# Selective-scan image network with convolution, attention and fp8 feed-forward stages

A Trainium2 kernel in Tile, and a series of changes to it. Each change is traced through the code, then its result is given.

The kernel runs two selective-scan layers over four images; each phase is one layer of one image, with 4 * 7 * 2 * 4 = 224 rounds. In a round the vector engine scans three channel groups, the scalar engine makes the decays, GpSimd multiplies the states by C, and `add_up` sums over the states on the tensor engine. Beside each phase a chain of `load`, `middle` or `tail` generators is stepped in C and F turns. `overlap` keeps up to three parts live, tries the oldest first, and lets a part step only if the PSUM banks held afterwards are at most `BANKS` = 2. Parts share 13 `w` slots and two `ps` banks, and `tc.manual_schedule` keeps the four compute engines in written order.

## The inputs

The reference program's inputs, by name, type and shape:

~~~text
x: float32 [4, 56, 56, 96]
L0_conv_norm_w: float32 [96]
L0_conv_norm_b: float32 [96]
L0_conv_in_w: float32 [384, 96]
L0_conv_out_w: float32 [96, 192]
L0_conv_ssm_dtw: float32 [4, 192, 12]
L0_conv_ssm_dtb: float32 [4, 192]
L0_conv_ssm_xw: float32 [4, 44, 192]
L0_conv_ssm_Alog: float32 [4, 192, 16]
L0_conv_ssm_D: float32 [4, 192]
L0_conv_dir_w: float32 [4]
L0_conv_norm2_w: float32 [96]
L0_conv_norm2_b: float32 [96]
L0_conv_ffn_w1: float32 [384, 96]
L0_conv_ffn_b1: float32 [384]
L0_conv_ffn_w2: float32 [96, 384]
L0_conv_ffn_b2: float32 [96]
L1_conv_dw_w: float32 [96, 1, 3, 3]
L1_conv_dw_b: float32 [96]
L1_conv_bn1_g: float32 [96]
L1_conv_bn1_b: float32 [96]
L1_conv_bn1_m: float32 [96]
L1_conv_bn1_v: float32 [96]
L1_conv_pw_w: float32 [96, 96]
L1_conv_pw_b: float32 [96]
L1_conv_bn2_g: float32 [96]
L1_conv_bn2_b: float32 [96]
L1_conv_bn2_m: float32 [96]
L1_conv_bn2_v: float32 [96]
L1_conv_ln_g: float32 [96]
L1_conv_ln_b: float32 [96]
L1_conv_in_proj_w: float32 [384, 96]
L1_conv_conv_w: float32 [192, 1, 3, 3]
L1_conv_conv_b: float32 [192]
L1_conv_x_proj_w: float32 [4, 38, 192]
L1_conv_dt_w: float32 [4, 192, 6]
L1_conv_dt_b: float32 [4, 192]
L1_conv_A_logs: float32 [768, 16]
L1_conv_Ds: float32 [768]
L1_conv_out_norm_g: float32 [192]
L1_conv_out_norm_b: float32 [192]
L1_conv_out_proj_w: float32 [96, 192]
L1_conv_fus_w: float32 [96, 192]
L1_conv_fus_b: float32 [96]
L1_conv_fus_ln_g: float32 [96]
L1_conv_fus_ln_b: float32 [96]
L2_attn_Wqkv: float32 [96, 288]
L2_attn_bqkv: float32 [288]
L2_attn_Wff: float32 [96, 96]
L2_attn_bff: float32 [96]
L2_ffn_W1: float32 [384, 96]
L2_ffn_b1: float32 [384]
L2_ffn_W2: float32 [96, 384]
L2_ffn_b2: float32 [96]
L3_attn_Wqkv: float32 [96, 288]
L3_attn_bqkv: float32 [288]
L3_attn_Wff: float32 [96, 96]
L3_attn_bff: float32 [96]
L3_ffn_W1: float32 [384, 96]
L3_ffn_b1: float32 [384]
L3_ffn_W2: float32 [96, 384]
L3_ffn_b2: float32 [96]
~~~

## The kernel

This version passes the check below. Parts that the changes do not touch are left out, as marked.

~~~python
from contextlib import ExitStack
from itertools import chain
import numpy as np
import concourse.bass as bass
import concourse.tile as tile
from concourse import mybir
from concourse._compat import with_exitstack
from concourse.masks import make_identity
F32 = mybir.dt.float32
F16 = mybir.dt.float16
BF16 = mybir.dt.bfloat16
F8 = mybir.dt.float8e5
AF = mybir.ActivationFunctionType
ALU = mybir.AluOpType
AX = mybir.AxisListType
NB = 4
HS = 56
L = HS * HS
C = 96
DI = 192
NS = 16
NE = 2
NG = 3
NQ = 4
NT = 112
CW = 448
CR = CW // HS
NCW = L // CW
CS = 448
NCS = L // CS
RANK = (12, 6)
NW = 13
NWIN = 3
OWN = (4, 5)
FULL = 4 * NCS * NE * NQ - 13
TURNS = (150, 150, 150, 150, 150, 220, 220, 220)
BANKS = 2
DEPTH = 3
ORDER = ((0, 0), (0, 1), (1, 0), (1, 1))
WD = NE * 128 + C + NE + NE * NQ * NG
class Cols:
    def __init__(self, rows):
        self.rows, self.parts, self.at, self.n = rows, [], {}, 0
    def add(self, name, a):
        a = np.asarray(a)
        a = a.reshape(a.shape[0], -1)
        if a.shape[0] < self.rows:
            a = np.concatenate([a, np.zeros((self.rows - a.shape[0], a.shape[1]), a.dtype)], 0)
        self.at[name] = (self.n, a.shape[1])
        self.parts.append(a)
        self.n += a.shape[1]
    def array(self):
        return np.ascontiguousarray(np.concatenate(self.parts, 1))
def _in_blocks(w):
    u, z = w[..., :DI], w[..., DI:]
    return np.concatenate([u[..., :128], z[..., :128], u[..., 128:], z[..., 128:]], -1)
# ... lines 57 to 131 left out
class Net:
    def __init__(self, ctx, tc, aps, at, out):
        self.tc, self.nc, self.aps, self.at, self.out = tc, tc.nc, aps, at, out
        pool = lambda name, **kw: ctx.enter_context(tc.tile_pool(name=name, **kw))
        self.const = pool("const", bufs=1)
        self.big = pool("big", bufs=1)
        self.psum = pool("psum", bufs=1, space=bass.MemoryType.PSUM)
        self.dram = pool("dram", bufs=1, space=bass.MemoryType.DRAM)
        self.setup()
        self.dg = None
        self.U = [self.big.tile([C, L], F32, name=f"U{e}") for e in range(NE)]
        self.Y = [self.big.tile([C, L], F32, name=f"Y{e}") for e in range(NE)]
        self.sp = pool("scan", bufs=2)
        self.wp = pool("work", bufs=2)
        d = lambda name, *shape: [self.dram.tile(list(shape), F32, name=f"{name}{i}") for i in range(NB)]
        self.xd, self.xrd = d("x", C, L), d("xr", C, L)
        self.ud, self.zd, self.yd, self.md = d("u", DI, L), d("z", DI, L), d("y", DI, L), d("m", DI, L)
    def ps(self):
        return self.psum.tile([128, 512], F32, tag="ps", name="ps", bufs=BANKS)
    def w(self, rows=128):
        return self.wp.tile([128, CW], F32, tag="w", name="w", bufs=NW)[:rows]
    def par(self, group, name):
        a, n = self.at[group][name]
        return self.tiles[group][:, a : a + n]
    def fold(self, name, w, g=None):
        nc = self.nc
        n = w.shape[1]
        o = self.const.tile([C, n], F32, name=name)
        if g is not None:
            nc.vector.tensor_scalar_mul(o, w, g)
            w = o
        ps = self.ps()
        nc.tensor.matmul(ps[:C, :n], self.avg96, w, start=True, stop=True)
        nc.vector.tensor_tensor(o, w, ps[:C, :n], ALU.subtract)
        return o
    def fold_bias(self, name, w, b, extra=None):
        nc = self.nc
        o = self.const.tile([128, 3], F32, name=name)
        ps = self.ps()
        for m in range(3):
            nc.tensor.matmul(ps[:, m : m + 1], w[:, 128 * m : 128 * m + 128], b, start=True, stop=True)
        if extra is None:
            nc.vector.tensor_copy(o, ps[:, :3])
        else:
            nc.vector.tensor_tensor(o, ps[:, :3], extra, ALU.add)
        return o
    def small(self, name, rows, cols, *terms):
        nc = self.nc
        o = self.const.tile([rows, cols], F32, name=name)
        ps = self.ps()
        for i, (a, b) in enumerate(terms):
            nc.tensor.matmul(ps[:rows, :cols], a, b, start=i == 0, stop=i == len(terms) - 1)
        nc.vector.tensor_copy(o, ps[:rows, :cols])
        return o
    def setup(self):
# ... lines 187 to 189 left out
        for g in ("c96", "c128", "w128"):
            t = const.tile(list(self.aps[g].shape), F32, name=g)
            nc.scalar.dma_start(t, self.aps[g])
            self.tiles[g] = t
        self.qkv = const.tile([C + 1, 2, 3 * C], F32, name="qkv")
        for n in range(2):
            nc.scalar.dma_start(self.qkv[C : C + 1, n, :], self.aps["bqkv"][n : n + 1, :])
        self.ident = const.tile([128, 128], F32, name="ident")
        make_identity(nc, self.ident)
        self.four = const.tile([128, 32], F32, name="four")
        nc.vector.tensor_reduce(self.four, self.ident.rearrange("p (s d) -> p d s", s=4), AX.X, ALU.add)
        self.sel = const.tile([128, NQ, 128], F32, name="sel")
# ... lines 202 to 206 left out
        self.avg96 = const.tile([C, C], F32, name="avg96")
        nc.vector.memset(self.avg96, 1.0 / C)
        self.cen96 = const.tile([C, C], F32, name="cen96")
        nc.vector.tensor_tensor(self.cen96, self.ident[:C, :C], self.avg96, ALU.subtract)
        self.avg192 = const.tile([128, 1], F32, name="avg192")
        nc.vector.memset(self.avg192, 1.0 / DI)
        self.neg192 = const.tile([128, 128], F32, name="neg192")
        nc.vector.memset(self.neg192, -1.0 / DI)
        self.cen192 = const.tile([128, 128], F32, name="cen192")
        nc.vector.tensor_tensor(self.cen192, self.ident, self.neg192, ALU.add)
        self.power = const.tile([128, 4], F32, name="power")
        nc.vector.memset(self.power, -0.5)
        self.eps = {}
        for e in (1e-5, 1e-6):
            self.eps[e] = const.tile([128, 1], F32, name=f"eps{int(1e6 * e + 0.5)}")
            nc.vector.memset(self.eps[e], e)
        self.mask = const.tile([C, 6, 16], F32, name="mask")
        nc.gpsimd.memset(self.mask, 16.0**-0.5)
        nc.gpsimd.affine_select(
            out=self.mask, in_=self.mask, compare_op=ALU.is_ge, fill=0.0, base=0,
            pattern=[[-16, 6], [0, 16]], channel_multiplier=1,
        )
        nc.gpsimd.affine_select(
            out=self.mask, in_=self.mask, compare_op=ALU.is_ge, fill=0.0, base=15,
            pattern=[[16, 6], [0, 16]], channel_multiplier=-1,
        )
        w = const.tile([128, 4], F32, name="wts")
        m = const.tile([128, 1], F32, name="wmax")
# ... lines 235 to 239 left out
        nc.vector.reciprocal(m, m)
        nc.vector.tensor_scalar(w, w, m, None, ALU.mult)
        self.cscale = const.tile([128, 4], F32, name="cscale")
        nc.vector.memset(self.cscale, 1.0)
        nc.vector.tensor_copy(self.cscale[:NS], w[:NS])
        self.skip = []
        for l in range(2):
            dv = par("c128", f"{l}D")[:C].rearrange("p (e k) -> p e k", e=NE)
            s = const.tile([C, NE], F32, name=f"dsum{l}")
            if l == 0:
                dw = const.tile([C, NE, 4], F32, name="dw")
                nc.vector.tensor_tensor(dw, dv, w[:C].unsqueeze(1).to_broadcast([C, NE, 4]), ALU.mult)
                dv = dw
            nc.vector.tensor_reduce(s, dv, AX.X, ALU.add)
            g = const.tile([C, NE, C], F32, name=f"skip{l}")
# ... lines 255 to 258 left out
        for n, bias in (("bn1", "1dw_b"), ("bn2", "1pw_b")):
            s = const.tile([C, 1], F32, name=n + "s")
            t = const.tile([C, 1], F32, name=n + "t")
            nc.scalar.activation(s, par("c96", f"1{n}_v"), AF.Sqrt, bias=self.eps[1e-5][:C])
            nc.vector.reciprocal(s, s)
            nc.vector.tensor_tensor(s, s, par("c96", f"1{n}_g"), ALU.mult)
            nc.vector.tensor_tensor(t, par("c96", bias), par("c96", f"1{n}_m"), ALU.subtract)
            nc.vector.tensor_tensor(t, t, s, ALU.mult)
            nc.vector.tensor_tensor(t, t, par("c96", f"1{n}_b"), ALU.add)
            bn[n] = (s, t)
        self.bn1 = bn["bn1"]
        self.w1q = const.tile([C, 2, 3, 128], F8, name="w1q")
        self.w2q = const.tile([128, 2, 3, C], F8, name="w2q")
        self.b1q = const.tile([128, 2, 3], F32, name="b1q")
        self.b2q = const.tile([C, 2], F32, name="b2q")
        with tc.tile_pool(name="stage", bufs=1) as st:
            t = st.tile([C, 2, 3, 128], F32, name="q96")
            nc.scalar.dma_start(t.rearrange("p l m f -> p (l m f)"), self.aps["q96"])
            nc.vector.tensor_copy(self.w1q, t, saturate=False)
            t = st.tile([128, 2, 3, C], F32, name="q128")
            nc.scalar.dma_start(t.rearrange("p l m f -> p (l m f)"), self.aps["q128"])
            nc.vector.tensor_copy(self.w2q, t, saturate=False)
            for n, l in enumerate("23"):
                t = st.tile([128, 3], F8, name="b1s")
                nc.vector.tensor_copy(t, par("c128", l + "b1"), saturate=False)
                nc.vector.tensor_copy(self.b1q[:, n, :], t)
                t = st.tile([C, 1], F8, name="b2s")
                nc.vector.tensor_copy(t, par("c96", l + "b2"), saturate=False)
                nc.vector.tensor_copy(self.b2q[:, n : n + 1], t)
            t = st.tile(list(self.aps["w96"].shape), F32, name="w96")
# ... lines 289 to 301 left out
            self.wff = const.tile([C, 2, C], F32, name="wff")
            self.wqt = const.tile([C, 2, C], F32, name="wqt")
            for n, l in enumerate("23"):
                f = st.tile([C, 3 * C], F32, name="qkvf")
                w = par("w96", l + "qkv")
                ps = self.ps()
                nc.tensor.matmul(ps[:C, : 3 * C], self.avg96, w, start=True, stop=True)
                nc.vector.tensor_tensor(self.qkv[:C, n], w, ps[:C, : 3 * C], ALU.subtract)
                ps = self.ps()
# ... lines 311 to 314 left out
            t = st.tile([C, C], F32, name="pws")
# ... lines 316 to 321 left out
            for n, s in (("a", slice(0, 128)), ("b", slice(128, DI))):
                rows = s.stop - s.start
                y = self.small("wy" + n, rows, C, (out[:, s], par("w96", "1fb")))
                for l, p in ((self.wyg, "1g"), (self.wyb, "1b")):
                    t = const.tile([rows, C], F32, name="w" + p + n)
                    nc.vector.tensor_scalar_mul(t, y, par("c128", p + n)[:rows])
                    l.append(t)
    def in_order(self, a, orient, lo, n):
        a = a.rearrange("p (h w) -> p w h" if orient else "p (h w) -> p h w", w=HS)
        return a[:, lo // HS : (lo + n) // HS, :]
    def pp(self):
        return self.psum.tile([128, 512], F32, tag="pp", name="pp", bufs=1)[:, :CS]
    def project_step(self, ch):
        ch.ps = self.pp()
        for e in range(NE):
            self.nc.tensor.matmul(
                ch.ps.rearrange("p (a b) -> p a b", b=HS), ch.par.wx[:, e],
                self.in_order(self.U[e], ch.orient, ch.c * CS, CS), start=e == 0, stop=e == NE - 1,
            )
    def parameters(self, ch):
# ... lines 342 to 347 left out
        if ch.step == 0:
            self.p = p = Step()
            wd = sp.tile([128, WD], F32, name="wd")
# ... lines 351 to 357 left out
            p.na = sp.tile([128, NE, NQ, NG], F32, name="na")
            p.carry = sp.tile([128, NE, NQ, NG], F32, name="carry")
        ch.par = self.p
    def rows(self, ch):
        nc, sp, p = self.nc, self.sp, ch.par
        if ch.step == 0:
            na = p.na.rearrange("p e q g -> p (e q g)")
            nc.scalar.activation(na, p.alog, AF.Exp)
            nc.vector.tensor_scalar_mul(na, na, -1.0)
        ch.cf = sp.tile([128, CS], F32, name="cf")
        if ch.l == 0:
            nc.scalar.activation(ch.cf, ch.ps, AF.Copy, scale=self.cscale[:, ch.k : ch.k + 1])
        else:
            nc.scalar.copy(ch.cf, ch.ps)
    def step_sizes(self, ch):
        nc = self.nc
        ch.cd = self.dram.tile([2 * NS, CS], F32, tag="cd", name="cd", bufs=3)
        nc.sync.dma_start(ch.cd, ch.cf[: 2 * NS])
        self.step_size(ch, 0)
    def step_size(self, ch, e):
        rows = slice(64 * e + 32, 64 * e + 32 + RANK[ch.l])
        ch.ps = self.pp()[:C]
        self.nc.tensor.matmul(ch.ps, ch.par.wt[rows], ch.cf[rows], start=True, stop=True)
    def softplus(self, ch):
        for e in range(NE):
            if e:
                self.step_size(ch, e)
            dt = self.sp.tile([C, CS], F32, name="dtc")
            self.nc.scalar.activation(dt, ch.ps, AF.Softplus, bias=ch.par.dtb[:, e : e + 1])
            ch.dtc.append(dt)
    def times_u(self, ch, e):
        du = self.sp.tile([C, CS], F32, name="duc")
        self.nc.gpsimd.tensor_tensor(
            du.rearrange("p (a b) -> p a b", b=HS),
            ch.dtc[e].rearrange("p (a b) -> p a b", b=HS),
            self.in_order(self.U[e], ch.orient, ch.c * CS, CS),
            ALU.mult,
        )
        ch.duc.append(du)
    def park(self, l, t):
        d = self.dram.tile([C, CS], F32, tag="dd", name="dd", bufs=8)
        self.nc.sync.dma_start(d, t)
        l.append(d)
    def spread(self, l, d, name):
        t = self.sp.tile([128, NG, CS], F32, name=name)
        for s in range(4):
            self.nc.sync.dma_start(t[32 * s : 32 * s + 32], d.rearrange("(g d) t -> d g t", d=32))
        l.append(t)
    def fetch(self, ch, q):
        t = self.sp.tile([128, 2, CS], F32, name="cb", bufs=6)
        rows = ch.cd.rearrange("(k n) t -> n k t", k=2)
        for s in range(4):
            self.nc.sync.dma_start(t[32 * s : 32 * s + 32], rows[q + 4 * s].partition_broadcast(32))
        ch.cb.append(t)
    def prepare(self, ch, follow, r):
        if r == 0:
            self.spread(ch.du, ch.dud[1], "du")
            self.spread(ch.dt, ch.dtd[1], "dt")
            self.fetch(ch, 3)
        if follow is None:
            return
        if r == 0:
# ... lines 420 to 437 left out
    def prepare_ahead(self, far, r):
        if far is not None:
            if r == 5:
                self.parameters(far)
            elif r == 7:
                self.project_step(far)
    def spread_b(self, ch, q):
        ps = self.psum.tile([128, 512], F32, tag="b", name="b", bufs=1)[:, :CS]
        self.nc.tensor.matmul(ps, self.sel[:, q], ch.cf, start=True, stop=True)
        return ps
    def scans(self):
        nc, sp = self.nc, self.sp
        chunks = []
        for l in range(2):
            for i in range(NB):
                for n, (orient, rev) in enumerate(ORDER):
                    for step in range(NCS):
# ... lines 455 to 457 left out
                        ch.c = NCS - 1 - step if rev else step
                        ch.first = n == 0 and step == 0
                        ch.skip = n == 0
                        ch.last = n == 3 and step == NCS - 1
                        for n_ in ("dt", "du", "cb", "dtc", "duc", "dtd", "dud"):
                            setattr(ch, n_, [])
# ... lines 464 to 474 left out
        def decay(n, g):
            ch, e, q = rounds[n]
            da = self.psum.tile([128, 512], F32, tag="da", name="da", bufs=3)[:, :CS]
            nc.scalar.activation(da, ch.dt[e][:, g], AF.Exp, scale=ch.par.na[:, e, q, g : g + 1])
            return da
        def begin(n):
            ch, e, q = rounds[n]
            b = self.spread_b(ch, q)
            v = sp.tile([128, NG, CS], F32, name="v", bufs=3)
            ahead = NQ * e + q not in OWN
            if ahead:
                nc.gpsimd.tensor_tensor(v[:, 2], ch.du[e][:, 2], ch.cb[q][:, 1], ALU.mult)
            return b, v, ahead
        nxt = begin(0)
        das = [decay(0, g) for g in range(NG)]
        late = None
        for n, (ch, e, q) in enumerate(rounds):
# ... lines 492 to 496 left out
            for g in range(2 if ahead else 3):
                nc.vector.tensor_tensor(v[:, g], ch.du[e][:, g], b, ALU.mult)
            more = n + 1 < len(rounds)
            if more:
# ... lines 501 to 503 left out
            self.prepare_ahead(afters.get(ch), r)
            if late is not None and late[2] == 0 and n > 1:
                self.keep_sums(*rounds[n - 2])
            for g in range(NG):
# ... lines 508 to 510 left out
                nc.vector.tensor_tensor_scan(
                    v[:, g, way], da[:, way], v[:, g, way], at[:, g : g + 1] if ch.step else 0.0, ALU.mult, ALU.add
                )
                if g == 2 and ch.step < NCS - 1:
                    nc.scalar.copy(at.unsqueeze(2), v[:, :, end : end + 1])
                if more:
                    das[g] = decay(n + 1, g)
            hc = sp.tile([128, NG, CS], F32, name="hc")
            nc.gpsimd.tensor_tensor(hc, v, ch.cb[q][:, 0].unsqueeze(1).to_broadcast([128, NG, CS]), ALU.mult)
            if late is not None:
                self.add_up(*late)
            late = (ch, e, q, hc)
# ... lines 523 to 525 left out
    def add_up(self, ch, e, q, hc):
        nc = self.nc
        if q == 0:
            self.y = self.psum.tile([128, 512], F32, tag="y", name="y", bufs=1)[:, :CS]
        for n, g in enumerate((0, 1, 2, 2)):
            nc.tensor.matmul(
                self.y[32 * n : 32 * n + 32], self.four, hc[:, g], start=q == 0 or n == 3, stop=n == 3,
            )
        if q < NQ - 1:
            return
        o = self.y[:C].rearrange("p (a b) -> p a b", b=HS)
        a, w = (self.U[e], self.skip[ch.l][:, e]) if ch.skip else (self.Y[e], self.ident[:C, :C])
        nc.tensor.matmul(o, w, self.in_order(a, ch.orient, ch.c * CS, CS), start=False, stop=True)
    def keep_sums(self, ch, e, q):
        y = self.in_order(self.Y[e], ch.orient, ch.c * CS, CS)
        self.nc.scalar.copy(y, self.y[:C].rearrange("p (a b) -> p a b", b=HS))
        if ch.last:
            self.nc.sync.dma_start(self.yd[ch.i][C * e : C * e + C], self.Y[e])
    def factor(self, x):
        xc = self.ps()[:C, :CW]
        self.nc.tensor.matmul(xc, self.cen96, x, start=True, stop=True)
        return xc
    def squares(self, xc):
        sq = self.w(xc.shape[0])
        self.nc.scalar.activation(sq, xc, AF.Square)
        return sq
    def spread_factor(self, eps, *terms):
        nc = self.nc
        ps = self.ps()
        blocks = [slice(q * NT, (q + 1) * NT) for q in range(4)]
        for q, b in enumerate(blocks):
            for n, (sq, avg) in enumerate(terms):
                nc.tensor.matmul(ps[:NT, q : q + 1], sq[:, b], avg, start=n == 0, stop=n == len(terms) - 1)
        yield "F0"
        rs = self.wp.tile([NT, 4], F32, name="rs", bufs=6)
        nc.scalar.activation(rs, ps[:NT, :4], AF.Identity, bias=self.eps[eps][:NT])
        nc.gpsimd.tensor_tensor(rs, rs, self.power[:NT], ALU.pow)
        yield "C1"
        ps = self.ps()[:C, :CW]
        for q, b in enumerate(blocks):
            nc.tensor.matmul(
                ps[:, b], rs[:, q : q + 1].to_broadcast([NT, C]), self.ident[:NT, :NT], start=True, stop=True
            )
        return ps
    def normed(self, eps, x, held, out=None):
        xc = self.factor(x)
        yield "F0"
        sq = self.squares(xc)
        yield "C1"
        f = yield from self.spread_factor(eps, (sq, self.avg96[:, :1]))
        yield f"C{held}"
        out = self.w(C) if out is None else out
        self.nc.vector.tensor_tensor(out, x, f, ALU.mult)
        return out
    def project(self, l, i, xr, s):
# ... lines 581 to 585 left out
        for m in (1, 2):
            ps.append(self.ps()[:, :CW])
            nc.tensor.matmul(ps[-1], self.in_w[l][:, 128 * m : 128 * m + 128], xr, start=True, stop=True)
        yield "C1"
        t = [self.w(), self.w()]
# ... lines 591 to 593 left out
        p = self.ps()[:, :CW]
        nc.tensor.matmul(p, self.in_w[l][:, :128], xr, start=True, stop=True)
        yield "F0"
        nc.sync.dma_start(self.zd[i][:128, s], t[0])
# ... lines 598 to 600 left out
        nc.scalar.activation(t, p, AF.Identity, bias=b[:, 0:1])
        yield "C0"
        nc.sync.dma_start(d[:128, s], t)
    def get(self, d, rows, s):
        t = self.w(rows)
        self.nc.sync.dma_start(t, d[:, s])
        return t
    def diagonals(self, *weights):
        t = self.wp.tile([128, 9, 192], F32, name="dg", bufs=1)
        out, n = [], 0
        for w in weights:
            p = w.shape[0]
            d = t[:p, :, n : n + p]
            for tap in range(9):
                self.nc.gpsimd.tensor_scalar_mul(d[:, tap], self.ident[:p, :p], w[:, tap : tap + 1])
                yield "F0"
            out.append(d)
            n += p
        return out
    def conv(self, diag, win, lo, *parts):
        taps = [4, 0, 1, 2, 3, 5, 6, 7, 8]
        for n, tap in enumerate(taps):
            dy, dx = tap // 3 - 1, tap % 3 - 1
            x0, x1 = max(0, -dx), min(HS, HS - dx)
            for ps, r0, rows in parts:
                o = ps.rearrange("p (a b) -> p a b", b=HS)
                a, e = max(r0, -dy), min(r0 + rows, HS - dy)
                self.nc.tensor.matmul(
                    o[:, a - r0 : e - r0, x0:x1], diag[:, tap], win[:, a + dy - lo : e + dy - lo, x0 + dx : x1 + dx],
                    start=n == 0, stop=n == 8,
                )
            if n % 2 and n < 8:
                yield "C1"
    def window(self, d, rows, c):
        lo, hi = max(0, CR * c - 1), min(HS, CR * c + CR + 1)
        t = self.wp.tile([128, CR + 2, HS], F32, name="win", bufs=NWIN)[:rows]
        self.nc.sync.dma_start(
            t[:, : hi - lo].rearrange("p a b -> p (a b)"), d[:, lo * HS : hi * HS]
        )
        return t, lo
    def overlap(self, part, n, depth):
        live, c = [], 0
        while live or c < n:
            if self.slot == "C" and c < n and len(live) < depth:
                live.append([part(c), "C0", 0])
                c += 1
            for g in list(live):
                new = int(g[1][1:])
                if g[1][0] == self.slot and sum(h[2] for h in live) - g[2] + new <= BANKS:
                    g[1], g[2] = next(g[0], None), new
                    if g[1] is None:
                        live.remove(g)
            yield
    def load(self, i):
        nc = self.nc
        def part(c):
            s = slice(c * CW, (c + 1) * CW)
            t = self.w(NT)[:, : 4 * C].rearrange("q (t c) -> q t c", t=4)
            nc.sync.dma_start(t, self.aps["x"][i, s].rearrange("(t q) c -> q t c", q=NT))
            yield "C0"
            yield "C1"
            ps = self.ps()[:C, :CW]
            for q in range(4):
                nc.tensor.transpose(ps[:, q * NT : (q + 1) * NT], t[:, q, :], self.ident[:NT, :NT])
            yield "F0"
            x = self.w(C)
            nc.scalar.copy(x, ps)
            yield "C1"
            nc.sync.dma_start(self.xd[i][:, s], x)
            xr = yield from self.normed(1e-6, x, 0)
            yield from self.project(0, i, xr, s)
        yield from self.overlap(part, NCW, DEPTH)
    def middle(self, i):
        nc = self.nc
        par = self.par
        w2 = par("w128", "0w2").rearrange("p (m c) -> p m c", m=3)
        def part(c):
            s = slice(c * CW, (c + 1) * CW)
            d, z = self.yd[i], self.zd[i]
            ya, yb, za, zb = self.get(d[:128], 128, s), self.get(d[128:], 64, s), self.get(z[:128], 128, s), self.get(z[128:], 64, s)
            x = self.get(self.xd[i], C, s)
            yield "C0"
            yield "C1"
            nc.vector.tensor_tensor(ya, ya, za, ALU.mult)
            nc.vector.tensor_tensor(yb, yb, zb, ALU.mult)
            ps = self.ps()[:C, :CW]
            nc.tensor.matmul(ps, par("w128", "0outa"), ya, start=True, stop=False)
            nc.tensor.matmul(ps, par("w128", "0outb")[:64], yb, start=False, stop=True)
            yield "C1"
            nc.vector.tensor_tensor(x, x, ps, ALU.add)
            xr = yield from self.normed(1e-6, x, 1)
            g, ps = [], [self.ps()[:, :CW]]
            nc.tensor.matmul(ps[0], self.w1[:, :128], xr, start=True, stop=True)
            yield "C0"
            g.append(self.w())
            nc.scalar.activation(g[0], ps[0], AF.Gelu, bias=self.b1[:, :1])
            yield "C2"
            for m in (1, 2):
                ps.append(self.ps()[:, :CW])
                nc.tensor.matmul(ps[m], self.w1[:, m * 128 : (m + 1) * 128], xr, start=True, stop=True)
            yield "C0"
            for m in (1, 2):
                g.append(self.w())
                nc.scalar.activation(g[m], ps[m], AF.Gelu, bias=self.b1[:, m : m + 1])
            yield "C1"
            ps = self.ps()[:C, :CW]
            for m in range(3):
                nc.tensor.matmul(ps, w2[:, m, :], g[m], start=m == 0, stop=m == 2)
            yield "C1"
            nc.vector.scalar_tensor_tensor(x, ps, par("c96", "0ffn_b2"), x, ALU.add, ALU.add)
            nc.sync.dma_start(self.xd[i][:, s], x)
            xr = yield from self.normed(1e-5, x, 0)
            yield from self.project(1, i, xr, s)
        yield from self.overlap(part, NCW, DEPTH)
        if self.dg is None:
            yield from self.run(self.diagonals(par("c128", "1conv_wa"), par("c128", "1conv_wb")[:64]))
            self.dg = self.got
        dga, dgb = self.dg
        def convolve(c):
            s = slice(c * CW, (c + 1) * CW)
            wa, lo = self.window(self.md[i][:128], 128, c)
            wb, _ = self.window(self.md[i][128:], 64, c)
            yield "C0"
            yield "C1"
            ps = self.ps()[:, :CW]
# ... lines 726 to 732 left out
            nc.sync.dma_start(self.ud[i][:128, s], t)
            yield "C0"
            t = self.w(64)
            for h in range(2):
                nc.scalar.activation(
                    t[:, h * CW // 2 : (h + 1) * CW // 2], o[h], AF.Silu, bias=par("c128", "1conv_bb")[:64]
                )
            yield "C0"
            nc.sync.dma_start(self.ud[i][128:, s], t)
        yield from self.overlap(convolve, NCW, 2)
    def run(self, part):
        def whole(_):
            yield "C1"
            self.got = yield from part
        yield from self.overlap(whole, 1, 1)
    def tail(self, i):
# ... lines 749 to 754 left out
        def part(c):
            s = slice(c * CW, (c + 1) * CW)
            d, z = self.yd[i], self.zd[i]
            za, zb = self.get(z[:128], 128, s), self.get(z[128:], 64, s)
            win, lo = self.window(self.xd[i], C, c)
            yield "C0"
            yield "C1"
            ps = self.ps()[:C, :CW]
            yield from self.conv(dgx, win, lo, (ps, c * CR, CR))
            ya, yb = self.get(d[:128], 128, s), self.get(d[128:], 64, s)
            yield "F0"
            fo = self.w(C)
            nc.scalar.activation(fo, ps, AF.Relu, bias=self.bn1[1], scale=self.bn1[0])
            yield "C1"
            ps = self.ps()[:C, :CW]
            nc.tensor.matmul(ps, self.wc, fo, start=True, stop=False)
            nc.tensor.matmul(ps, self.wyb[0], za, start=False, stop=False)
            nc.tensor.matmul(ps, self.wyb[1], zb, start=False, stop=True)
            yield "F0"
            nc.scalar.activation(fo, ps, AF.Identity, bias=self.bf)
            yield "C1"
            pa = self.ps()[:, :CW]
            nc.tensor.matmul(pa, self.cen192, ya, start=True, stop=False)
            nc.tensor.matmul(pa, self.neg192[:64], yb, start=False, stop=True)
            yield "F1"
            sa = self.squares(pa)
            yield "C1"
            nc.vector.tensor_tensor(za, za, pa, ALU.mult)
            pb = self.ps()[:64, :CW]
            nc.tensor.matmul(pb, self.neg192[:, :64], ya, start=True, stop=False)
            nc.tensor.matmul(pb, self.cen192[:64, :64], yb, start=False, stop=True)
            yield "F1"
            nc.scalar.activation(yb, pb, AF.Square)
            yield "C1"
            nc.vector.tensor_tensor(zb, zb, pb, ALU.mult)
            f = yield from self.spread_factor(1e-5, (sa, self.avg192), (yb, self.avg192[:64]))
            yield "F0"
            rs = self.w(C)
            nc.scalar.copy(rs, f)
            yield "C1"
            ps = self.ps()[:C, :CW]
            nc.tensor.matmul(ps, self.wyg[0], za, start=True, stop=False)
            nc.tensor.matmul(ps, self.wyg[1], zb, start=False, stop=True)
            yield "C1"
            nc.vector.tensor_tensor(rs, rs, ps, ALU.mult)
            nc.vector.tensor_tensor(fo, fo, rs, ALU.add)
            xc = self.factor(fo)
            yield "F0"
            sq = self.squares(xc)
            nc.scalar.activation(fo, xc, AF.Copy, scale=par("c96", "1fus_ln_g"))
            yield "C1"
            f = yield from self.spread_factor(1e-5, (sq, self.avg96[:, :1]))
            yield "C1"
            nc.vector.tensor_tensor(fo, fo, f, ALU.mult)
            x = self.w(C)
            r = c * CR - lo
            nc.vector.scalar_tensor_tensor(
                x, fo, par("c96", "1fus_ln_b"), win[:, r : r + CR].rearrange("p a b -> p (a b)"), ALU.add, ALU.add
            )
            nc.sync.dma_start(self.md[i][:C, s], x)
            yield from self.gram(0, i, c, x, s)
        yield from self.overlap(part, NCW, DEPTH)
        for n in range(2):
            yield from self.run(self.attention(n))
            wq, bq = self.got
            def ffn(c):
                s = slice(c * CW, (c + 1) * CW)
                d = self.md[i][:C]
                x, xr = self.get(d, C, s), self.get(self.xrd[i], C, s)
                yield "C0"
                yield "C1"
                ps = self.ps()[:C, :CW]
                nc.tensor.matmul(ps, wq, xr, start=True, stop=True)
                yield "C1"
                nc.vector.scalar_tensor_tensor(x, ps, bq, x, ALU.add, ALU.add)
                xc = self.factor(x)
                yield "F0"
                sq = self.squares(xc)
                xs = self.w(C)
                nc.scalar.copy(xs, xc)
                yield "C1"
                f = yield from self.spread_factor(1e-5, (sq, self.avg96[:, :1]))
                yield "C1"
                xq = self.wp.tile([C, CW], F8, name="xq", bufs=DEPTH)
                nc.vector.tensor_tensor(xq, xs, f, ALU.mult, saturate=False)
                h = self.wp.tile([128, 3, CW], F16, name="h", bufs=2)
                ps = self.ps()[:, :CW]
                nc.tensor.matmul(ps, self.w1q[:, n, 0, :], xq, start=True, stop=True)
                yield "F0"
                nc.scalar.copy(h[:, 0], ps)
                yield "C2"
                ps = []
                for m in (1, 2):
                    ps.append(self.ps()[:, :CW])
                    nc.tensor.matmul(ps[-1], self.w1q[:, n, m, :], xq, start=True, stop=True)
                yield "F0"
                for m in (1, 2):
                    nc.scalar.copy(h[:, m], ps[m - 1])
                yield "C1"
                hq = self.wp.tile([128, 3, CW], F8, name="hq", bufs=2)
                for m in range(3):
                    nc.vector.tensor_scalar(h[:, m], h[:, m], self.b1q[:, n, m : m + 1], 0.0, ALU.add, ALU.max)
                nc.vector.tensor_copy(hq, h, saturate=False)
                ps = self.ps()[:C, :CW]
                for m in range(3):
                    nc.tensor.matmul(ps, self.w2q[:, n, m, :], hq[:, m], start=m == 0, stop=m == 2)
                yield "F0"
                y = self.wp.tile([C, CW], F16, name="yq", bufs=2)
                nc.scalar.copy(y, ps)
                yield "C1"
                nc.vector.tensor_scalar(y, y, self.b2q[:, n : n + 1], None, ALU.add)
                nc.vector.tensor_tensor(x, x, y, ALU.add)
                if n == 0:
                    nc.sync.dma_start(d[:, s], x)
                    yield from self.gram(1, i, c, x, s)
                    return
                ps = self.ps()
                for q in range(4):
                    nc.tensor.transpose(ps[:NT, q * C : (q + 1) * C], x[:, q * NT : (q + 1) * NT], self.ident[:C, :C])
                yield "F0"
                o = self.w()
                nc.scalar.copy(o[:NT, : 4 * C], ps[:NT, : 4 * C])
                yield "C0"
                nc.sync.dma_start(
                    self.out[i, s].rearrange("(t q) c -> q t c", q=NT),
                    o[:NT, : 4 * C].rearrange("q (t c) -> q t c", t=4),
                )
            yield from self.overlap(ffn, NCW, DEPTH)
    def gram(self, n, i, c, x, s):
        nc = self.nc
        xr = self.wp.tile([C + 1, CW], F32, name="xra", bufs=DEPTH)
        nc.vector.memset(xr[C : C + 1], 1.0)
        yield from self.normed(1e-5, x, 1, xr[:C])
        nc.sync.dma_start(self.xrd[i][:, s], xr[:C])
        m = C + 1
# ... lines 890 to 897 left out
        for q in range(4):
            a = t[:NT, q * m : (q + 1) * m]
            nc.tensor.matmul(ps, a, a, start=q == 0, stop=q == 3)
        yield "C0"
        if c == 0:
            self.g = self.wp.tile([m, m], F32, name="gram", bufs=2)
# ... lines 904 to 906 left out
    def attention(self, n):
        nc = self.nc
        m = C + 1
        def step(rows, *terms):
            ps = self.ps()[:rows, :C]
            nc.tensor.matmul(ps, *terms, start=True, stop=True)
            o = self.wp.tile([m, C], F32, tag="at", name="at", bufs=2)[:rows]
            return ps, o
# ... lines 915 to 918 left out
        yield "C1"
        nc.vector.tensor_tensor(kv, ps, self.mask.rearrange("p a b -> p (a b)"), ALU.mult)
        ps, p = step(C, kv, self.wff[:, n])
        yield "C1"
        nc.vector.tensor_copy(p, ps)
        l = "23"[n]
        ps = self.ps()[:C, :1]
        nc.tensor.matmul(ps, p, self.par("c96", l + "bq"), start=True, stop=True)
        yield "C1"
        bq = self.wp.tile([C, 1], F32, name="bq", bufs=2)
        nc.vector.tensor_tensor(bq, ps, self.par("c96", l + "bff"), ALU.add)
        ps, _ = step(C, self.wqt[:, n], p)
        yield "C0"
        wq = self.wp.tile([C, C], F32, name="wq", bufs=2)
        nc.vector.tensor_copy(wq, ps)
        return wq, bq
class Step:
    pass
@with_exitstack
def tile_net(ctx: ExitStack, tc: tile.TileContext, aps, at, out):
    net = Net(ctx, tc, aps, at, out)
    def alone(stage):
        net.slot = "C"
        for _ in stage:
            net.slot = "CF"[net.slot == "C"]
    alone(net.load(0))
    beside = [
        [net.load(1), net.load(2), net.load(3)], [net.middle(0)], [net.middle(1)], [net.middle(2)], [net.middle(3)],
        [net.tail(0)], [net.tail(1)], [net.tail(2)],
    ]
    rounds = 4 * NCS * NE * NQ
    E = mybir.EngineType
    with tc.manual_schedule(engines={E.PE, E.Activation, E.DVE, E.Pool}):
        rest = iter(())
        for slot, n, r in net.scans():
            p, u = divmod(n, rounds)
            net.slot = slot
            if slot == "C" and u == 2 and p < 8:
                rest, taken = chain(*beside[p]), 0
            if u < 2 or p == 8:
                continue
            if slot == "F":
                next(rest, None)
            elif (r != 2 or p > 4) and taken * FULL <= TURNS[p] * u:
                taken += 1
                next(rest, None)
            if u == FULL and slot == "F":
                for _ in rest:
                    net.slot = "CF"[net.slot == "C"]
    alone(net.tail(3))
def kernel(**inputs):
    import concourse.bacc as _bacc
    from concourse.bass_utils import run_bass_kernel_spmd as _run
    shape, dtype = inputs["x"].shape, inputs["x"].dtype
    data, at = lay_out(inputs)
    nc = _bacc.Bacc("TRN2", target_bir_lowering=False, num_devices=1)
    arrays, aps = {}, {}
    for name, a in data.items():
        arrays[f"in_{name}_dram"] = a
        aps[name] = nc.dram_tensor(
            f"in_{name}_dram", a.shape, mybir.dt.from_np(a.dtype), kind="ExternalInput"
        ).ap()
    out = nc.dram_tensor("out_0_dram", (NB, L, C), mybir.dt.from_np(dtype), kind="ExternalOutput").ap()
    with tile.TileContext(nc) as tc:
        tile_net(tc, aps, at, out)
    r = _run(nc, [arrays], core_ids=[0])
    return r.results[0]["out_0_dram"].reshape(shape)
~~~

## The check

Each version is built for the chip and then run in the instruction-level simulator with its race detector on. The run must end, and the outputs must be finite and agree with the reference within bounds. A version can fail by a data race (a PSUM bank conflict among them), a semaphore race, a deadlock, NaN or inf, wrong values, a read of memory that it has not written, or a refusal by the build. The simulator fills memory that was never written with NaN and refuses most reads of bytes that still belong to an earlier tile. Tile gives a tile its slot at its first write; tiles of one tag take their slots in the order in which the code first writes them, while other ready work may be reordered; a deadlock over slots is found when the kernel is built.

## Change 1, to the kernel above

This one passes the check and is taken as given; a later change starts from it.

~~~diff
--- before.py
+++ after.py
@@ -963,8 +963,13 @@
                 taken += 1
                 next(rest, None)
             if u == FULL and slot == "F":
-                for _ in rest:
+                left = 0
+                while True:
                     net.slot = "CF"[net.slot == "C"]
+                    if next(rest, rest) is rest:
+                        break
+                    left += 1
+                print("phase", p, "turns", taken, "left", left)
     alone(net.tail(3))
 def kernel(**inputs):
     import concourse.bacc as _bacc
~~~

## Change 2, to the kernel above

~~~diff
--- before.py
+++ after.py
@@ -837,7 +837,7 @@
                 yield "C1"
                 xq = self.wp.tile([C, CW], F8, name="xq", bufs=DEPTH)
                 nc.vector.tensor_tensor(xq, xs, f, ALU.mult, saturate=False)
-                h = self.wp.tile([128, 3, CW], F16, name="h", bufs=2)
+                h = self.wp.tile([128, 3, CW], F16, name="h", bufs=1)
                 ps = self.ps()[:, :CW]
                 nc.tensor.matmul(ps, self.w1q[:, n, 0, :], xq, start=True, stop=True)
                 yield "F0"
~~~

The change reduces the `h` tiles in `ffn` from two buffers to one. Two things are to be checked: whether each part's `nc.vector.tensor_copy(hq, h, saturate=False)` is written before the next part's first `nc.scalar.copy(h[:, 0], ps)`, and whether the bank test in `overlap` lets a part waiting at `yield "C2"` proceed before a later part reaches its own `h`.

`overlap` starts one part per C turn and tries older parts first, so the second part of `ffn` runs one C turn behind the first. In one C turn the first writes `xq` and its first `w1q` matmul, and the second writes the last matmuls of `spread_factor`; each holds one bank. In the F turn the first writes `nc.scalar.copy(h[:, 0], ps)` and holds none. The second stands at a `"C1"` and keeps its bank.

At the next C turn the first part's `yield "C2"` gives 1 - 0 + 2 = 3 > `BANKS`, so it stays. The second gets 1 - 1 + 1 = 1, writes its matmul, and in the F turn writes its own `h[:, 0]`. The first part's `hq` copy is not yet written.

The second `h` waits for the only slot. That slot is released by the first part's `tensor_copy(hq, h, saturate=False)`, which reads `h[:, 1]` and `h[:, 2]`. Their copies stand on Activation, kept in written order, behind the waiting copy. The circle is closed.

Verdict: it deadlocks.

Result: the version deadlocked.

~~~text
DeadlockException: Deadlock detected!
Tile h_44362 (needed by I-44374, InstTensorCopy from kernel.py::844) is waiting for a slot of tag 'h' (without tag= or offset=, a tile's tag is its name) of pool 'work' (bufs=1); all of that tag's slots are held by h_44325.
Tile pp_44393 (needed by I-44394, InstMatmult from kernel.py::380) is waiting for a slot of tag 'pp' (without tag= or offset=, a tile's tag is its name) of pool 'psum' (bufs=1); all of that tag's slots are held by pp_44358.
Tile wd_48695 (needed by I-48696, InstDMACopy from kernel.py::351) is waiting for a slot of tag 'wd' (without tag= or offset=, a tile's tag is its name) of pool 'scan' (bufs=2); all of that tag's slots are held by wd_44187, wd_46511.
[cut]
~~~

## Change 3, to the kernel above

~~~diff
--- before.py
+++ after.py
@@ -650,6 +650,7 @@
                     g[1], g[2] = next(g[0], None), new
                     if g[1] is None:
                         live.remove(g)
+            self.held = sum(h[2] for h in live)
             yield
     def load(self, i):
         nc = self.nc
@@ -680,9 +681,10 @@
             ya, yb, za, zb = self.get(d[:128], 128, s), self.get(d[128:], 64, s), self.get(z[:128], 128, s), self.get(z[128:], 64, s)
             x = self.get(self.xd[i], C, s)
             yield "C0"
-            yield "C1"
-            nc.vector.tensor_tensor(ya, ya, za, ALU.mult)
-            nc.vector.tensor_tensor(yb, yb, zb, ALU.mult)
+            yield "C0"
+            nc.gpsimd.tensor_tensor(ya, ya, za, ALU.mult)
+            nc.gpsimd.tensor_tensor(yb, yb, zb, ALU.mult)
+            yield "C1"
             ps = self.ps()[:C, :CW]
             nc.tensor.matmul(ps, par("w128", "0outa"), ya, start=True, stop=False)
             nc.tensor.matmul(ps, par("w128", "0outb")[:64], yb, start=False, stop=True)
~~~

The change moves the two `ya`/`yb` products in `middle` from the vector engine to GpSimd, gives them their own `"C0"` step ahead of the matmuls, and records `self.held` in `overlap`. Two things are to be checked: whether the `NW` slots of `w` suffice in the resulting order of first writes and releases, and whether the products' place in the Pool order leaves no circular wait with the scan.

Each part of `middle` loads five `w` tiles in one C turn and writes its products two C turns later; a `"C0"` step adds no bank, so `overlap` never holds them back. In the third C turn the first part's products, which end `za` and `zb`, are written ahead of the third part's loads: 3 + 5 + 5 = 13 = `NW`. After its products a part holds four at most, `x` and three `g`. `project` fills both banks with one pair of matmuls, so parts leave it two C turns apart or more, and a new part's five stand beside two parts past their products: 5 + 4 + 4 = 13.

The products read and write SBUF tiles only; the Trainium skill's page "PSUM — Partial Sum Buffer" bars GpSimd from PSUM, which they do not touch. On Pool they wait for loads written two C turns before, whose slots are released by work written earlier still. The scan's Pool work behind them, such as the `hc` product, feeds none of those loads. Every wait points backwards, and `self.held` issues no instruction.

Verdict: it passes the check.

Result: the version passed the check.

## Change 4, to the kernel above

~~~diff
--- before.py
+++ after.py
@@ -784,10 +784,11 @@
             nc.tensor.matmul(pb, self.neg192[:, :64], ya, start=True, stop=False)
             nc.tensor.matmul(pb, self.cen192[:64, :64], yb, start=False, stop=True)
             yield "F1"
-            nc.scalar.activation(yb, pb, AF.Square)
-            yield "C1"
-            nc.vector.tensor_tensor(zb, zb, pb, ALU.mult)
-            f = yield from self.spread_factor(1e-5, (sa, self.avg192), (yb, self.avg192[:64]))
+            sb = self.squares(pb)
+            yield "C1"
+            ab = self.w(64)
+            nc.vector.tensor_tensor(ab, zb, pb, ALU.mult)
+            f = yield from self.spread_factor(1e-5, (sa, self.avg192), (sb, self.avg192[:64]))
             yield "F0"
             rs = self.w(C)
             nc.scalar.copy(rs, f)
~~~

The change makes `tail` put the square of `pb` in a new `w` tile `sb` and the product of `zb` and `pb` in a new `w` tile `ab`. Two things are to be checked: whether the matmul with `self.wyg[1]` reads the product of `zb` and `pb`, and whether the `NW` slots of `w` cover the tiles live across overlapping parts.

`nc.tensor.matmul(ps, self.wyg[1], zb, start=False, stop=True)` still names `zb`, which now stays the unmultiplied load; the product lands in `ab`. That is a fault of values. A circular wait over slots is found when the kernel is built, so it is met first.

Take the C turn in which the first part reaches `ab`. The second is one C turn behind, and the third waits before its convolution because those two fill both banks. The first holds `za`, `zb`, `fo`, `sa`, `sb`: 5. The second, having just squared its `pa`, holds `za`, `zb`, `ya`, `yb`, `fo`, `sa`: 6. The third holds `za`, `zb`: 2. That is 13 = `NW`, and `ab` is the fourteenth.

Its product waits on the vector engine. `sa` and `sb` end with the `spread_factor` matmuls, which need a `ps` bank. One bank is `pb`, read by the waiting product; the other is the second part's `pa`, read by a product behind it. The second's `ya` and `yb` end with matmuls behind `spread_factor`. The rest are read later still.

Verdict: it deadlocks.

Result: the version deadlocked.

~~~text
DeadlockException: Deadlock detected!
Tile w_40937 (needed by I-40938, InstTensorTensor from kernel.py::790) is waiting for a slot of tag 'w' (without tag= or offset=, a tile's tag is its name) of pool 'work' (bufs=13); all of that tag's slots are held by w_40547, w_40549, w_40589, w_40591, w_40627, w_40629, w_40785, w_40813, w_40815, w_40824, w_40864, w_40911, w_40913.
Tile da_40953 (needed by I-40954, InstActivation from kernel.py::478) is waiting for a slot of tag 'da' (without tag= or offset=, a tile's tag is its name) of pool 'psum' (bufs=3); all of that tag's slots are held by da_40906, da_40909, da_40917.
Tile ps_40939 (needed by I-40940, InstMatmult from kernel.py::558) is waiting for a slot of tag 'ps' (without tag= or offset=, a tile's tag is its name) of pool 'psum' (bufs=2); all of that tag's slots are held by ps_40898, ps_40901.
[cut]
~~~

## Change 5, on top of change 1

~~~diff
--- before.py
+++ after.py
@@ -837,7 +837,7 @@
                 yield "C1"
                 xq = self.wp.tile([C, CW], F8, name="xq", bufs=DEPTH)
                 nc.vector.tensor_tensor(xq, xs, f, ALU.mult, saturate=False)
-                h = self.wp.tile([128, 3, CW], F16, name="h", bufs=2)
+                h = self.wp.tile([128, 3, CW], F16, name="h", bufs=1)
                 ps = self.ps()[:, :CW]
                 nc.tensor.matmul(ps, self.w1q[:, n, 0, :], xq, start=True, stop=True)
                 yield "F0"
@@ -859,7 +859,7 @@
                 for m in range(3):
                     nc.tensor.matmul(ps, self.w2q[:, n, m, :], hq[:, m], start=m == 0, stop=m == 2)
                 yield "F0"
-                y = self.wp.tile([C, CW], F16, name="yq", bufs=2)
+                y = self.wp.tile([C, CW], F16, name="yq", bufs=DEPTH)
                 nc.scalar.copy(y, ps)
                 yield "C1"
                 nc.vector.tensor_scalar(y, y, self.b2q[:, n : n + 1], None, ALU.add)
@@ -953,9 +953,9 @@
         for slot, n, r in net.scans():
             p, u = divmod(n, rounds)
             net.slot = slot
-            if slot == "C" and u == 2 and p < 8:
+            if slot == "C" and u == 1 and p < 8:
                 rest, taken = chain(*beside[p]), 0
-            if u < 2 or p == 8:
+            if u < 1 or p == 8:
                 continue
             if slot == "F":
                 next(rest, None)
~~~

The change gives `h` one buffer and `yq` `DEPTH` buffers, and starts each phase's `rest` chain at `u == 1`. Two things are to be checked: whether each part's `tensor_copy` from `h` to `hq` is written before the next part's first write of `h`, and whether `keep_sums` issues the previous phase's last store to `self.yd` before the new chain loads from it.

Two parts of `ffn` run one C turn apart. After the F turn in which the first writes `nc.scalar.copy(h[:, 0], ps)`, the second still holds one bank, from the last matmuls of `spread_factor`. At the C turn the first needs 0 + 1 + 2 = 3 banks against `BANKS` = 2 and stays at `yield "C2"`. The second steps with 1 and in the next F turn writes its own `h[:, 0]`, before the first part's `hq` copy is written.

With one `h` slot that write waits for the first part's `tensor_copy(hq, h, saturate=False)`. The copy needs `h[:, 1]` and `h[:, 2]`, whose writes stand behind the waiting one in Activation's written order. Nothing on the circle can move; the third `yq` buffer is not on it.

A phase has 224 rounds, and `self.keep_sums(*rounds[n - 2])` stores its last one in the next phase's round 1, the round in which the chain now starts; the version it starts from begins a round later. A load written ahead of that store would read unwritten bytes, a fault of its own. The build meets the slot deadlock first.

Verdict: it deadlocks.

Result: the version deadlocked.

~~~text
DeadlockException: Deadlock detected!
Tile h_44336 (needed by I-44347, InstTensorCopy from kernel.py::844) is waiting for a slot of tag 'h' (without tag= or offset=, a tile's tag is its name) of pool 'work' (bufs=1); all of that tag's slots are held by h_44281.
Tile y_44387 (needed by I-44388, InstMatmult from kernel.py::531) is waiting for a slot of tag 'y' (without tag= or offset=, a tile's tag is its name) of pool 'psum' (bufs=1); all of that tag's slots are held by y_44223.
Tile wd_48695 (needed by I-48696, InstDMACopy from kernel.py::351) is waiting for a slot of tag 'wd' (without tag= or offset=, a tile's tag is its name) of pool 'scan' (bufs=2); all of that tag's slots are held by wd_44199, wd_46512.
[cut]
~~~

## Change 6, to the kernel above

~~~diff
--- before.py
+++ after.py
@@ -779,15 +779,17 @@
             yield "F1"
             sa = self.squares(pa)
             yield "C1"
-            nc.vector.tensor_tensor(za, za, pa, ALU.mult)
+            aa = self.w()
+            nc.vector.tensor_tensor(aa, za, pa, ALU.mult)
             pb = self.ps()[:64, :CW]
             nc.tensor.matmul(pb, self.neg192[:, :64], ya, start=True, stop=False)
             nc.tensor.matmul(pb, self.cen192[:64, :64], yb, start=False, stop=True)
             yield "F1"
-            nc.scalar.activation(yb, pb, AF.Square)
-            yield "C1"
-            nc.vector.tensor_tensor(zb, zb, pb, ALU.mult)
-            f = yield from self.spread_factor(1e-5, (sa, self.avg192), (yb, self.avg192[:64]))
+            sb = self.squares(pb)
+            yield "C1"
+            ab = self.w(64)
+            nc.vector.tensor_tensor(ab, zb, pb, ALU.mult)
+            f = yield from self.spread_factor(1e-5, (sa, self.avg192), (sb, self.avg192[:64]))
             yield "F0"
             rs = self.w(C)
             nc.scalar.copy(rs, f)
~~~

The change makes `tail` write the products of `za` with `pa` and `zb` with `pb` to new `w` tiles `aa` and `ab`, and the square of `pb` to `sb`. Two things are to be checked: whether the `NW` slots of `w` cover the tiles live across overlapping parts, and whether the matmuls with `self.wyg[0]` and `self.wyg[1]` read those products.

`aa` is written by one product and read by nothing after it, so its slot returns at once. At its write 13 tiles are live, 6 + 5 + 2 over the three parts, but the `pb` matmuls find a free bank and end `ya` and `yb`, so `aa` gets a slot.

One C turn later the first part holds `za`, `zb`, `fo`, `sa`, `sb` (5), the second `za`, `zb`, `ya`, `yb`, `fo`, `sa` (6), and the third, kept off the banks, `za`, `zb` (2): all 13 of `NW`. The product into `ab` waits. `sa` and `sb` end with the `spread_factor` matmuls, which need a `ps` bank; one is `pb`, read by the waiting product, the other the second part's `pa`, read by its `aa` product behind on the vector engine. The second's `ya` and `yb` end with matmuls behind `spread_factor`. The circle is closed.

`self.wyg[0]` and `self.wyg[1]` are still multiplied with `za` and `zb`, now plain loads. That second fault concerns values, and the deadlock is found at the build, before them.

Verdict: it deadlocks.

Result: the version deadlocked.

~~~text
DeadlockException: Deadlock detected!
Tile w_40938 (needed by I-40939, InstTensorTensor from kernel.py::791) is waiting for a slot of tag 'w' (without tag= or offset=, a tile's tag is its name) of pool 'work' (bufs=13); all of that tag's slots are held by w_40547, w_40549, w_40589, w_40591, w_40627, w_40629, w_40785, w_40813, w_40815, w_40824, w_40864, w_40912, w_40914.
Tile da_40955 (needed by I-40956, InstActivation from kernel.py::478) is waiting for a slot of tag 'da' (without tag= or offset=, a tile's tag is its name) of pool 'psum' (bufs=3); all of that tag's slots are held by da_40907, da_40910, da_40918.
Tile ps_40940 (needed by I-40941, InstMatmult from kernel.py::558) is waiting for a slot of tag 'ps' (without tag= or offset=, a tile's tag is its name) of pool 'psum' (bufs=2); all of that tag's slots are held by ps_40899, ps_40902.
[cut]
~~~
